# A change to a kernel

A Trainium2 kernel in Tile. Each change is traced through the code before it is run; then its result is given, and at the end why.

## The inputs

From the reference program:

~~~python
kernel_name = 'mk_sandwich_d1_jaxref_r8_fc04b2'
~~~

The reference program's inputs, by name, type and shape:

~~~text
L0_attn_hidden_states: float32 [4, 512, 256]
L0_attn_in_proj_w: float32 [1024, 256]
L0_attn_conv_w: float32 [512, 4]
L0_attn_conv_b: float32 [512]
L0_attn_x_proj_w: float32 [48, 512]
L0_attn_dt_proj_w: float32 [512, 16]
L0_attn_dt_proj_b: float32 [512]
L0_attn_A: float32 [512, 16]
L0_attn_D: float32 [512]
L0_attn_out_proj_w: float32 [256, 512]
L0_ffn_w_router: float32 [256, 16]
L0_ffn_we1: float32 [16, 256, 128]
L0_ffn_we3: float32 [16, 256, 128]
L0_ffn_we2: float32 [16, 128, 256]
L0_ffn_ws1: float32 [256, 512]
L0_ffn_ws3: float32 [256, 512]
L0_ffn_ws2: float32 [512, 256]
~~~

## The kernel

This version passes the check below. Parts that the changes do not touch are left out, as marked.

~~~python
from contextlib import ExitStack
import concourse.bass as bass
import concourse.tile as tile
from concourse import mybir
from concourse.bass import ts
from concourse.masks import make_identity
from concourse._compat import with_exitstack
F32 = mybir.dt.float32
AF = mybir.ActivationFunctionType
ALU = mybir.AluOpType
AX = mybir.AxisListType
P = 128
B, L, D = 4, 512, 256
DI = 512
NS = 16
R = 16
KC = 4
E, H, HS = 16, 128, 512
TOPK = 4
EPS = 1e-5
CD = D // P
CI = DI // P
U = 256
NU = U // P
UB = L // U
N = B * UB
SS = 4
CS = P // SS
SG = NS // SS
CG = P // CS
NJ = 2
CP = CG // NJ
CSL = SG * CP
SLOTS = CI * CSL
YS = 2 * CP
FR = 42
START = 16
CH = HS // H
EX = CH + E
EB = 2
NB = EX // EB
MS = R + 1 + 2 * NS
RINGS = dict(
    x=3, xr=2, xn=1, xn_t=3, xp=3, sig=2, xt=4, gate=2, ssm=2, dt=1, u=2, mv=6, rstd=6,
    tail=4, bt=2, ct=2, xg=2, rep=3, delta=3, h=3, dbx=3, hc=11, yg=2, o=1, xn2=1, xn_t2=2, lg=2,
    cw=2, cw_t=1, w13=3, w2=4, cwb=4, th=2, g=3, q=2, res=1, f=1, y=1, h1=1, h3=1, po=1,
)
SHIFTS = dict(
# ... lines 49 to 71 left out
PATIENCE = dict(
# ... lines 73 to 95 left out
GROUPS = dict(
    fA=(1, "x stats rstd norm transpose evict"),
    fB=(1, "pad0 in tail conv sigmoid silu xg0"),
    fC=(1, "x_proj ssm store_bc dt softplus inputs rep"),
    fD=(1, "gin gsig gate xg1"),
    exps=(SLOTS, "exps"),
# ... lines 102 to 120 left out
GROUP_OF = {kind: (g, per) for g, (per, kinds) in GROUPS.items() for kind in kinds.split()}
def shift_of(name):
    kind = name[0] + str(name[2]) if name[0] == "xg" else name[0]
    g, per = GROUP_OF[kind]
    n = name[1] // per
    return SHIFTS[g][n] if g in SHIFTS else 0.0, PATIENCE[g][n] if g in PATIENCE else 0.1
class Plan:
    ACROSS = {
# ... lines 129 to 134 left out
    OTHER = dict(PE=0.15, DVE=0.15, ACT=0.15, POOL=0.15, SP=0.1)
    LAND, RATE = 2.5, 250.0
    TILED, SWITCH = ("sum", "conv", "x_proj", "dt"), 0.1
    BUSY = dict(POOL=5.35, ACT=0.35, SP=6.0)
    def __init__(self, bufs):
        self.bufs, self.tasks, self.names, self.users = bufs, [], {}, {}
    def add(self, name, eng, dur, rank, fn, deps=(), alloc=(), uses=(), kb=0, done=None):
        shift, patience = shift_of(name)
        rank += shift
# ... lines 144 to 153 left out
    def order(self):
        free, landed, was_tiled = dict(self.BUSY), 0.0, False
        filled = {ring: [] for ring in self.bufs}
        waits = {}
        after = {}
# ... lines 159 to 164 left out
        def seen(d, t):
            across = self.ACROSS[d["eng"]]
            return d["done"] if d["done"] is not None else d["end"] + across.get(t["eng"], self.OTHER[d["eng"]])
        def start(t):
            at = free.get(t["eng"], 0.0)
            for d in t["deps"]:
                at = max(at, seen(d, t))
            for ring, _ in t["alloc"]:
                if len(filled[ring]) >= self.bufs[ring]:
                    for d in self.users[filled[ring][-self.bufs[ring]]]:
                        if "end" not in d:
                            return None
                        if d["eng"] != t["eng"]:
                            at = max(at, seen(d, t))
            return at
        while ready:
            first = [t for t in ready if t["done"] is not None]
            if first:
                t = first[0]
                at = 0.0
            else:
                can = [(at, t) for t in ready for at in (start(t),) if at is not None]
                soonest, t = min(can, key=lambda c: (c[0], c[1]["rank"]))
                at, t = min(
                    (c for c in can if c[1]["eng"] == t["eng"] and c[0] <= soonest + c[1]["patience"]),
                    key=lambda c: (c[1]["rank"], c[1]["at"]),
                )
            ready.remove(t)
            for ring, key in t["alloc"]:
                filled[ring].append(key)
            t["start"] = at
            t["end"] = at + t["dur"]
            if t["eng"] == "PE":
                tiled = t["name"][0] in self.TILED
                t["end"] += self.SWITCH * (tiled != was_tiled)
                was_tiled = tiled
            if t["done"] is not None:
                t["end"] = t["done"]
            else:
                free[t["eng"]] = t["end"]
            if t["kb"] and t["done"] is None:
                landed = max(landed, t["end"]) + t["kb"] / self.RATE
                t["end"] = landed + self.LAND
            if t["done"] is None:
                out.append(t)
            for d in after.get(t["at"], ()):
                waits[d["at"]] -= 1
                if not waits[d["at"]]:
                    ready.append(d)
        left = [t["name"] for t in self.tasks if "end" not in t]
        assert not left, left[:20]
        return out
@with_exitstack
def mamba_then_moe(ctx: ExitStack, tc: tile.TileContext, a: dict, out: bass.AP):
    nc = tc.nc
    V, S, G, T = nc.vector, nc.scalar, nc.gpsimd, nc.tensor
    PSUM = bass.MemoryType.PSUM
    ctx.enter_context(tc.manual_schedule())
    const = ctx.enter_context(tc.tile_pool(name="const", bufs=1))
    stat = ctx.enter_context(tc.tile_pool(name="stat", bufs=6))
    work = ctx.enter_context(tc.tile_pool(name="work", bufs=1))
    dram = ctx.enter_context(tc.tile_pool(name="dram", bufs=N, space=bass.MemoryType.DRAM))
    ps_e = ctx.enter_context(tc.tile_pool(name="ps_e", bufs=RINGS["h"], space=PSUM))
    ps = ctx.enter_context(tc.tile_pool(name="ps", bufs=1, space=PSUM))
    x_in = a["x"].rearrange("b (h i p) d -> p (b h) i d", p=P, i=NU)
    out_v = out.rearrange("b (h i p) d -> p (b h) i d", p=P, i=NU)
    xs, xr = {}, {}
    def load_x(n, what=xs, nm="x"):
        what[n] = work.tile([P, NU, D], F32, name=nm, bufs=RINGS[nm])
        nc.sync.dma_start(out=what[n], in_=x_in[:, n])
    xs[0] = work.tile([P, NU, D], F32, name="x", bufs=3)
    nc.sync.dma_start(out=xs[0][:, 0], in_=x_in[:, 0, 0])
    nc.scalar.dma_start(out=xs[0][:, 1], in_=x_in[:, 0, 1])
    w_in = const.tile([P, CD, 2 * DI], F32, name="w_in")
    w_in_v = a["w_in"].rearrange("(k p) e -> p k e", p=P)
    nc.scalar.dma_start(out=w_in[:, :, 0:DI], in_=w_in_v[:, :, 0:DI])
    chan = const.tile([P, CI, KC + 2], F32, name="chan")
    nc.sync.dma_start(out=chan, in_=a["chan"].rearrange("(c p) k -> p c k", p=P))
    w_x = const.tile([P, CI, P // 2], F32, name="w_x")
    nc.sync.dma_start(out=w_x, in_=a["w_x"].rearrange("(c p) k -> p c k", p=P))
    one_row = const.tile([P, 1], F32, name="one_row")
    nc.sync.dma_start(out=one_row, in_=a["one_row"])
    w_dt = const.tile([P, DI], F32, name="w_dt")
    for h in range(2):
        nc.sync.dma_start(out=w_dt[h * P // 2 : h * P // 2 + R + 1, :], in_=a["w_dt"])
    a_rep = const.tile([P, CI, SG, CG], F32, name="a_rep")
    nc.sync.dma_start(out=a_rep, in_=a["a_rep"])
    nc.scalar.dma_start(out=w_in[:, :, DI:], in_=w_in_v[:, :, DI:])
    rsel = work.tile([P, CG, P], F32, name="w2", bufs=4)
    nc.sync.dma_start(out=rsel, in_=a["rsel"])
    for n in range(1, 3):
        load_x(n)
    w_out = const.tile([P, CI, D], F32, name="w_out")
    nc.sync.dma_start(out=w_out, in_=a["w_out"].rearrange("(c p) d -> p c d", p=P))
    w_r = const.tile([P, CD, E], F32, name="w_r")
    nc.sync.dma_start(out=w_r, in_=a["w_router"].rearrange("(k p) e -> p k e", p=P))
    ident = const.tile([P, P], F32, name="ident")
    make_identity(nc, ident)
    mhalf = const.tile([P, NU], F32, name="mhalf")
    G.memset(mhalf, -0.5)
    zero = const.tile([P, 1], F32, name="zero")
    G.memset(zero, 0.0)
    spare = const.tile([P, 1], F32, name="spare")
    S.activation(spare, zero, AF.Exp)
    def warm(n, bank):
        t = ps.tile([P, P], F32, name=bank)
        for _ in range(n):
            T.matmul(t, ident, ident, start=True, stop=True)
    warm(20, "f")
    sel = const.tile([P, CS], F32, name="sel")
    V.tensor_reduce(sel, ident.rearrange("p (m s) -> p m s", s=SS), AX.X, ALU.add)
    hb = const.tile([P, CI], F32, name="hb")
    V.tensor_scalar(hb, chan[:, :, KC], 0.5, None, ALU.mult)
    ident2 = const.tile([P, P // 2], F32, name="ident2")
    V.tensor_tensor(ident2, ident[:, : P // 2], ident[:, P // 2 :], ALU.add)
    taps = const.tile([P, CI, KC, P // 2], F32, name="taps")
    def make_taps():
        for c in range(CI):
            for k in range(KC):
                V.tensor_scalar_mul(taps[:, c, k, :], ident2, chan[:, c, k : k + 1])
    carry = const.tile([P, CI, SG, CG], F32, name="carry")
    conv_b = [chan[:, c, KC : KC + 1] for c in range(CI)]
    d_skip = [chan[:, c, KC + 1 : KC + 2] for c in range(CI)]
    def stats_of(t):
        st = stat.tile([P, 2, 3], F32, name="st", bufs=RINGS["mv"])
        V.bn_stats(st.rearrange("p i k -> p (i k)"), t.rearrange("p i d -> p d i"))
        return st
    def rstd_of(st, eps=EPS):
        rstd = stat.tile([P, NU], F32, name="rstd")
        off = stat.tile([P, NU], F32, name="off")
        G.tensor_scalar(rstd, st[:, :, 2], 1.0 / D, eps, ALU.mult, ALU.add)
        G.tensor_scalar(off, st[:, :, 1], -1.0, None, ALU.mult)
        G.tensor_tensor(rstd, rstd, mhalf, ALU.pow)
        G.tensor_tensor(off, off, rstd, ALU.mult)
        return off, rstd
    def normalize(dst, srcs, mr):
        for i, s in enumerate(srcs):
            S.activation(
                dst[:, i, :], s, AF.Identity, bias=mr[0][:, i : i + 1], scale=mr[1][:, i : i + 1]
            )
    def tiles_of(t):
        return [t[:, i, :] for i in range(NU)]
    plan = Plan(RINGS)
    add = plan.add
    live, q = {}, {}
    tails = {}
    for n in range(N):
        live[n] = {}
    reps, xgs, ygs, deltas, expo, dbxs, hcs, ys = {}, {}, {}, {}, {}, {}, {}, {}
    def ring(pool, shape, nm):
        return pool.tile(shape, F32, name=nm, bufs=RINGS[nm])
    def new_dram(n):
        u = live[n]
        u["xg"] = dram.tile([CI, P, 2, U], F32, name="xg")
        u["bc"] = dram.tile([2, SS, SG, U], F32, name="bc")
        u["rep"] = dram.tile([CI, P, 2, U], F32, name="rep")
    def to_xg(n, w, m, t):
        nc.sync.dma_start(out=live[n]["xg"][ts(m, 2), :, w].rearrange("j p t -> p j t"), in_=t)
    def to_rep(n, m, w, t):
        nc.sync.dma_start(out=live[n]["rep"][ts(m, 2), :, w].rearrange("j p t -> p j t"), in_=t)
    def in_proj(n, m, bank):
        t = q["in", n, m] = ps.tile([P, 2, U], F32, name=bank)
        for j in range(2):
            for k in range(CD):
                T.matmul(
                    t[:, j, :], w_in[:, k, ts(2 * m + j, P)], q["xn_t", n][:, k, :],
                    start=k == 0, stop=k == CD - 1,
                )
    def conv(n, m, banks):
        t = q["conv", n, m] = [ps.tile([P, U], F32, name=b) for b in banks]
        q["sig", n, m] = ring(work, [P, 2, U], "sig")
        q["xt", n, m] = ring(work, [P, 2, U], "xt")
        half = [slice(r * P // 2, (r + 1) * P // 2) for r in range(2)]
        for k in range(KC):
            for j in range(2):
                for r in range(2):
                    T.matmul(
                        t[j][half[r ^ j], :], taps[half[r], 2 * m + j, k, :],
                        q["pad", n, m][half[r], j, k : k + U], start=k == 0, stop=k == KC - 1,
                    )
    def sigmoid(n, m):
        t = q["sig", n, m]
        for j in range(2):
            S.activation(
                t[:, j, :], q["conv", n, m][j], AF.Tanh,
                scale=0.5, bias=hb[:, 2 * m + j : 2 * m + j + 1],
            )
        S.activation(t, t, AF.Copy, scale=0.5, bias=0.5)
    def silu(n, m):
        t = q["xt", n, m]
        for j in range(2):
            V.scalar_tensor_tensor(
                t[:, j, :], q["conv", n, m][j], conv_b[2 * m + j], q["sig", n, m][:, j, :],
                ALU.add, ALU.mult,
            )
    def x_proj(n, bank, between=lambda c: None):
        t = q["x", n] = ps.tile([P, U // 2], F32, name=bank)
        q["ssm", n] = ring(work, [P, U // 2], "ssm")
        for c in range(CI):
            for h in range(2):
                T.matmul(
                    t[ts(h, P // 2), :], w_x[:, c, :], q["xt", n, c // 2][:, c % 2, ts(h, U // 2)],
                    start=c == 0, stop=c == CI - 1,
                )
            if c % 2:
                between(c)
    def ssm(n):
        S.activation(q["ssm", n], q["x", n], AF.Identity, bias=one_row)
    def store_bc(n):
        dst = live[n]["bc"].rearrange("w s g t -> (w s g) t")
        for h in range(2):
            src = q["ssm", n][h * P // 2 + R + 1 : h * P // 2 + MS, :]
            nc.sync.dma_start(out=dst[:, ts(h, U // 2)], in_=src)
    def dt_proj(n, banks):
        t = q["dt", n] = [ps.tile([P, CI, U // 2], F32, name=b) for b in banks]
        q["sp", n] = ring(work, [P, CI, U], "dt")
        for c in range(CI):
            for h in range(2):
                rows = slice(h * P // 2, h * P // 2 + R + 1)
                T.matmul(
                    t[h][:, c, :], w_dt[rows, ts(c, P)], q["ssm", n][rows, :], start=True, stop=True
                )
    def softplus(n):
        for h in range(2):
            S.activation(q["sp", n][:, :, ts(h, U // 2)], q["dt", n][h], AF.Softplus)
    def load_bc(n):
        for w, nm in enumerate(("bt", "ct")):
            t = live[n][nm] = ring(work, [P, SG, U], nm)
            src = live[n]["bc"][w].rearrange("s g t -> s (g t)").partition_broadcast(CS)
            nc.sync.dma_start(out=t.rearrange("p g t -> p (g t)"), in_=src)
    def load_rep(i):
        t = reps[i] = ring(work, [P, CG, 2, U], "rep")
        for g in range(CG):
            src = live[i // CI]["rep"][i % CI, ts(g, CS)].rearrange("p w t -> p (w t)")
            nc.sync.dma_start(
                out=t[:, g].rearrange("p w t -> p (w t)"),
                in_=src.unsqueeze(1).to_broadcast([CS, SS, 2 * U]),
            )
    def place(k):
        return k // SLOTS, k // CSL % CI, k // CP % SG, k % CP
    def exps(k):
        n, c, g, p = place(k)
        h = expo[k] = ps_e.tile([P, NJ, U], F32, name="h")
        dt = reps[n * CI + c]
        for j in range(NJ):
            m = NJ * p + j
            S.activation(h[:, j, :], dt[:, m, 0, :], AF.Exp, scale=a_rep[:, c, g, m : m + 1])
        for j in range(1, NJ):
            S.copy(h[:, j, 0:1], zero)
    def inputs_of(k, parts=1):
        n, c, g, _ = place(k)
        t = dbxs[k // CP] = ring(work, [P, CG, U], "dbx")
        bt = live[n]["bt"][:, g, :].unsqueeze(1).to_broadcast([P, CG, U])
        for i in range(parts):
            m = ts(i, CG // parts)
            G.tensor_tensor(t[:, m], reps[n * CI + c][:, m, 1, :], bt[:, m], ALU.mult)
        if n % UB:
            G.tensor_tensor(t[:, :, 0], t[:, :, 0], deltas[n * CI + c][:, g, :], ALU.add)
    def first():
        st = stats_of(xs[0])
        rstd = stat.tile([P, NU], F32, name="rstd")
        G.tensor_scalar(rstd, st[:, :, 2], 1.0 / D, EPS, ALU.mult, ALU.add)
        G.tensor_tensor(rstd, rstd, mhalf, ALU.pow)
        xn = ring(work, [P, NU, D], "xn")
        for i in range(NU):
            V.tensor_scalar(
                xn[:, i, :], xs[0][:, i, :], st[:, i, 1:2], rstd[:, i : i + 1],
                ALU.subtract, ALU.mult,
            )
        xn_t = q["xn_t", 0] = ring(work, [P, CD, U], "xn_t")
        for k, nm in enumerate(("f", "h1")):
            t = ps.tile([P, U], F32, name=nm)
            for i in range(NU):
                T.transpose(t[:, ts(i, P)], xn[:, i, ts(k, P)], ident)
            (V.tensor_copy if k else S.copy)(xn_t[:, k, :], t)
        make_taps()
        for m in range(2):
            in_proj(0, m, ("h3", "y")[m])
        for m in range(2):
            xp = q["pad", 0, m] = ring(work, [P, 2, KC - 1 + U], "xp")
            G.memset(xp[:, :, 0 : KC - 1], 0.0)
            copy = V.tensor_copy if m else S.copy
            copy(xp[:, :, KC - 1 :], q["in", 0, m])
            t = tails[1, m] = ring(stat, [P, 2, KC - 1], "tail")
            copy(t, q["in", 0, m][:, :, U - KC + 1 :])
        for m in range(2):
            conv(0, m, (("po", "f"), ("h1", "h3"))[m])
        for m in range(2):
            sigmoid(0, m)
        for m in range(2):
            silu(0, m)
        S.activation(spare, zero, AF.Softplus)
        x_proj(0, "y", lambda c: warm(5 - c, "f"))
        ssm(0)
        store_bc(0)
        rp = reps[0] = ring(work, [P, CG, 2, U], "rep")
        us = [ring(work, [P, 2, U], "u") for m in range(2)]
        dt_proj(0, ("po", "h1"))
        warm(4, "f")
        softplus(0)
        dt = [q["sp", 0][:, ts(m, 2), :] for m in range(2)]
        load_bc(0)
        G.tensor_tensor(us[0][:, 0, :], dt[0][:, 0, :], q["xt", 0, 0][:, 0, :], ALU.mult)
        banks = iter("f h3 y po".split())
        spread = {}
        for h in range(2):
            for w, src in enumerate((dt[0][:, 0, :], us[0][:, 0, :])):
                t = spread[h, w] = ps.tile([P, 2, U], F32, name=next(banks))
                for j in range(2):
                    T.matmul(t[:, j, :], rsel[:, 2 * h + j, :], src, start=True, stop=True)
        for h in range(2):
            for w in range(2):
                V.tensor_copy(rp[:, ts(h, 2), w, :], spread[h, w])
        for i in range(2):
            exps(i)
        inputs_of(0, 2)
        G.tensor_tensor(us[0][:, 1, :], dt[0][:, 1, :], q["xt", 0, 0][:, 1, :], ALU.mult)
        for w, t in enumerate((dt, us)):
            nc.sync.dma_start(out=live[0]["rep"][1, :, w], in_=t[0][:, 1, :])
        load_rep(1)
        inputs_of(CP)
        G.tensor_tensor(us[1], dt[1], q["xt", 0, 1], ALU.mult)
        live[0]["dt and u"] = dt[1], us[1]
    for n in range(N):
        new_dram(n)
    first()
    def did(name, alloc=(), uses=(), eng="SP", end=0.0):
        add(name, eng, 0.0, -1.0, None, (), alloc, uses, done=end)
    did(("x", 0), [("x", ("x", 0))])
    for n in range(1, 3):
        did(("x", n), [("x", ("x", n))])
    did(("evict", 0), [("xn_t", ("xn_t", 0))], eng="ACT")
    for m in range(2):
        did(("tail", 0, m), [("tail", ("tail", 1, m))], eng="ACT")
        did(("silu", 0, m), [("xt", ("xt", 0, m))], eng="DVE")
        did(("inputs", 0, m), [("u", ("u", 0, m))], eng="POOL", end=5.35)
    did(("softplus", 0), [("dt", ("sp", 0))], eng="ACT")
    for w in range(2):
        did(("rep", 0, 0, w), (), [("sp", 0), ("u", 0, 0)], end=6.0)
        add(("rep", 0, 1, w), "SP", 0.6, 3.0 + w, lambda w=w: to_rep(0, 1, w, live[0]["dt and u"][w]),
            [("inputs", 0, 1)] if w else [], (), [("u", 0, 1) if w else ("sp", 0)], 256)
    for m in range(2):
        add(("xg", 0, 0, m), "SP", 0.9, 4.0 + m, lambda m=m: to_xg(0, 0, m, q["xt", 0, m]),
            (), (), [("xt", 0, m)], 256)
    did(("bc", 0), [("bt", ("bt", 0)), ("ct", ("ct", 0))])
    for i in range(2):
        did(("reps", i), [("rep", ("rep", i))])
    for i in range(2):
        did(("exps", i), [("h", ("h", i))], [("rep", 0)], eng="ACT")
        did(("dbx", i), [("dbx", ("dbx", i))], [("rep", 0), ("bt", 0)], eng="POOL")
    HOME = {2: ("h1", "h3")}
    def front(n, at, over):
        banks = HOME.get(n, ("f", "h3"))
        bank = banks[0]
        count = [0]
        def rank():
            count[0] += 1
            return at + over * count[0] / 48
        def key(nm, *m):
            return (nm, n) + m
        def once(name, eng, dur, fn, deps=(), alloc=(), uses=(), kb=0):
            prev = (name[0], n - 1) + name[2:]
            deps = list(deps) + ([prev] if prev in plan.names else [])
            add(name, eng, dur, rank(), fn, deps, alloc, uses, kb)
        mine = {}
        def bank_of(m):
            return banks[m] if 0 < n < 4 else bank
        def banked(name, dur, fn, deps, uses, readers):
            once(name, "PE", dur, fn, deps, [(bank_of(name[2]), ("bank", name))], uses)
        if n:
            if n > 2:
                once(key("x"), "SP", 0.5, lambda: load_x(n), (), [("x", key("x"))], (), 256)
            def stats():
                mine["mv"] = stats_of(xs[n])
            def rstd():
                mine["mr"] = rstd_of(mine["mv"])
            def norm():
                mine["xn"] = ring(work, [P, NU, D], "xn")
                normalize(mine["xn"], tiles_of(xs[n]), mine["mr"])
            def transpose():
                t = mine["t"] = ps.tile([P, CD, U], F32, name=bank)
                q["xn_t", n] = ring(work, [P, CD, U], "xn_t")
                for k in range(CD):
                    for i in range(NU):
                        T.transpose(t[:, k, ts(i, P)], mine["xn"][:, i, ts(k, P)], ident)
            def evict():
                S.copy(q["xn_t", n], mine["t"])
# ... lines 552 to 561 left out
            def pad0(m):
                xp = q["pad", n, m] = ring(work, [P, 2, KC - 1 + U], "xp")
                if n % UB:
                    G.tensor_copy(xp[:, :, 0 : KC - 1], tails.pop((n, m)))
                else:
                    G.memset(xp[:, :, 0 : KC - 1], 0.0)
            def pad(m):
                S.copy(q["pad", n, m][:, :, KC - 1 :], q["in", n, m])
                if (n + 1) % UB:
                    t = tails[n + 1, m] = ring(stat, [P, 2, KC - 1], "tail")
                    S.copy(t, q["in", n, m][:, :, U - KC + 1 :])
# ... lines 573 to 584 left out
            for m in range(2):
                once(key("conv", m), "PE", 1.89, lambda m=m: conv(n, m, banks), [("tail", n, m)],
                     [(b, ("bank", key("conv", m), b)) for b in banks] + [("sig", key("sig", m)), ("xt", key("xt", m))],
                     [key("xp", m)])
                held = [("bank", key("conv", m), b) for b in banks]
                once(key("sigmoid", m), "ACT", 1.4, lambda m=m: sigmoid(n, m), [key("conv", m)],
                     (), held + [key("sig", m)])
                once(key("silu", m), "DVE", 0.78, lambda m=m: silu(n, m), [key("sigmoid", m)],
                     (), held + [key("sig", m), key("xt", m)])
                once(key("xg", 0, m), "SP", 0.6, lambda m=m: to_xg(n, 0, m, q["xt", n, m]),
                     [key("silu", m)], (), [key("xt", m)], 256)
            def inputs(m):
                t = mine["u", m] = ring(work, [P, 2, U], "u")
                G.tensor_tensor(t, q["sp", n][:, ts(m, 2), :], q["xt", n, m], ALU.mult)
            once(key("x_proj"), "PE", 1.02, lambda: x_proj(n, bank), [key("silu", 1), key("silu", 0)],
                 [(bank, ("bank", key("x_proj"))), ("ssm", key("ssm"))], [key("xt", 0), key("xt", 1)])
            once(key("ssm"), "ACT", 0.27, lambda: ssm(n), [key("x_proj")], (),
                 [("bank", key("x_proj")), key("ssm")])
            once(key("store_bc"), "SP", 0.4, lambda: store_bc(n), [key("ssm")], (), [key("ssm")], 32)
            held = [("bank", key("dt"), b) for b in banks]
            once(key("dt"), "PE", 1.09, lambda: dt_proj(n, banks), [key("ssm")],
                 [(b, ("bank", key("dt"), b)) for b in banks] + [("dt", key("sp"))], [key("ssm")])
            once(key("softplus"), "ACT", 3.55, lambda: softplus(n), [key("dt")], (), held + [key("sp")])
            for m in range(2):
                once(key("inputs", m), "POOL", 1.23, lambda m=m: inputs(m), [key("softplus")],
                     [("u", key("u", m))], [key("sp"), key("xt", m)])
                once(key("rep", m, 0), "SP", 0.6, lambda m=m: to_rep(n, m, 0, q["sp", n][:, ts(m, 2), :]),
                     [key("softplus")], (), [key("sp")], 256)
                once(key("rep", m, 1), "SP", 0.6, lambda m=m: to_rep(n, m, 1, mine["u", m]),
                     [key("inputs", m)], (), [key("u", m)], 256)
        def gate_in(m):
            in_proj(n, 2 + m, bank_of(m))
            mine["gsig", m] = ring(work, [P, 2, U], "sig")
            mine["gate", m] = ring(work, [P, 2, U], "gate")
        def gate_sigmoid(m):
            t = mine["gsig", m]
            S.activation(t, q["in", n, 2 + m], AF.Tanh, scale=0.5)
        def gate(m):
            V.scalar_tensor_tensor(
                mine["gate", m], mine["gsig", m], 1.0, q["in", n, 2 + m], ALU.add, ALU.mult
            )
        for m in range(2):
            once(key("gin", m), "PE", 1.73, lambda m=m: gate_in(m), [key("evict")],
                 [(bank_of(m), ("bank", key("gin", m))), ("sig", key("gsig", m)), ("gate", key("gate", m))],
                 [key("xn_t")])
            once(key("gsig", m), "ACT", 0.49, lambda m=m: gate_sigmoid(m), [key("gin", m)],
# ... lines 631 to 640 left out
    def decay0(i):
        t = deltas[i] = ring(stat, [P, SG, CG], "delta")
        dt0 = reps[i][:, :, 0, 0].unsqueeze(1).to_broadcast([P, SG, CG])
        G.tensor_tensor(t, a_rep[:, i % CI], dt0, ALU.mult)
    def decay1(i):
        S.activation(deltas[i], deltas[i], AF.Exp)
    def delta(i):
        G.tensor_tensor(deltas[i], deltas[i], carry[:, i % CI], ALU.mult)
    def scan(k):
        n, c, g, p = place(k)
        h, dbx = expo[k], dbxs[k // CP]
        flat = h.rearrange("p j t -> p (j t)")
        V.tensor_tensor_scan(
            flat, flat, dbx[:, ts(p, NJ), :].rearrange("p j t -> p (j t)"), 0.0, ALU.mult, ALU.add
        )
    def times_c(k):
        n, c, g, p = place(k)
        hc = hcs[k] = ring(work, [P, NJ, U], "hc")
        ct = live[n]["ct"][:, g, :].unsqueeze(1).to_broadcast([P, NJ, U])
        V.tensor_tensor(hc, expo[k], ct, ALU.mult)
    def keep(k):
        n, c, g, p = place(k)
        S.copy(carry[:, c, g, ts(p, NJ)], expo[k][:, :, U - 1])
    def sum_y(k0):
        for k in range(k0, k0 + YS):
            n, c, g, p = place(k)
            if k % CSL == 0:
                ys[n, c] = ps.tile([P, U], F32, name="y")
            for j in range(NJ):
                m = NJ * p + j
                T.matmul(
                    ys[n, c][m * CS : (m + 1) * CS, :], sel, hcs[k][:, j, :],
                    start=g == 0, stop=g == SG - 1,
                )
    def load_xg(i):
        xgs[i] = ring(work, [P, 2, U], "xg")
        nc.sync.dma_start(out=xgs[i], in_=live[i // CI]["xg"][i % CI])
    def close(n, c):
        xg = xgs[n * CI + c]
        V.scalar_tensor_tensor(xg[:, 0, :], xg[:, 0, :], d_skip[c], ys[n, c], ALU.mult, ALU.add)
    def gated_y(n, c):
        xg = xgs[n * CI + c]
        if c % 2 == 0:
            ygs[n, c // 2] = ring(work, [P, 2, U], "yg")
        G.tensor_tensor(ygs[n, c // 2][:, c % 2, :], xg[:, 0, :], xg[:, 1, :], ALU.mult)
    for k in range(N * SLOTS):
        n, c, g, p = place(k)
        i = n * CI + c
        if k % SLOTS == 0 and n:
            add(("bc", n), "SP", 1.2, k - 14, lambda n=n: load_bc(n), [("store_bc", n), ("bc", n - 1)],
                [("bt", ("bt", n)), ("ct", ("ct", n))], (), 1024)
        if k % CSL == 0:
            if i > 1:
# ... lines 694 to 710 left out
        if k % CP == 0 and d > 1:
            add(("dbx", d), "POOL", 2.58 if n % UB else 2.32, k - 3, lambda k=k: inputs_of(k),
                [("reps", i), ("bc", n), ("dbx", d - 1)] + ([("delta", i)] if n % UB else []),
                [("dbx", ("dbx", d))], [("rep", i), ("bt", n)] + ([("delta", i)] if n % UB else []))
        add(("scan", k), "DVE", 1.13, k, lambda k=k: scan(k), [("exps", k), ("dbx", d)], (),
            [("h", k), ("dbx", d)])
# ... lines 717 to 735 left out
    def chain(n):
        z = {}
        bank = "f" if n else "h1"
# ... lines 739 to 741 left out
        def step(nm, eng, dur, fn, deps=(), alloc=(), uses=(), kb=0):
            count[0] += 1
            prev = [(nm, n - 1)] if n else []
            add((nm, n), eng, dur, base + 0.05 * count[0], fn, list(deps) + prev, alloc, uses, kb)
        def own(nm):
            return (nm, n)
        def out_proj(h):
            if h == 0:
                z["o"] = ps.tile([P, NU, D], F32, name=bank)
            for i in range(NU):
                for c in range(2 * h, 2 * h + 2):
                    T.matmul(
                        z["o"][:, i, :], ygs[n, h][:, c % 2, ts(i, P)], w_out[:, c, :],
                        start=c == 0 and i == 0, stop=c == CI - 1, skip_group_check=True,
                    )
        def stats1():
            z["mv"] = stats_of(z["o"])
        def rstd1(eps):
            z["mr"] = rstd_of(z["mv"], eps)
        def norm1():
            z["on"] = ring(work, [P, NU, D], "o")
            normalize(z["on"], tiles_of(z["o"]), z["mr"])
        def add1():
            G.tensor_tensor(xr[n], xr[n], z["on"], ALU.add)
        def stats2():
            z["mv"] = stats_of(xr[n])
        def norm2():
            z["xn"] = ring(work, [P, NU, D], "xn2")
            normalize(z["xn"], tiles_of(xr[n]), z["mr"])
        def transpose():
            t = z["t"] = ps.tile([P, CD, U], F32, name=bank)
            r["xn_t"] = ring(work, [P, CD, U], "xn_t2")
            for k in range(CD):
                for i in range(NU):
                    T.transpose(t[:, k, ts(i, P)], z["xn"][:, i, ts(k, P)], ident)
        def evict():
            S.copy(r["xn_t"], z["t"])
        def router():
            t = z["r"] = ps.tile([P, NU, E], F32, name=bank)
            for i in range(NU):
                for k in range(CD):
                    T.matmul(
                        t[:, i, :], r["xn_t"][:, k, ts(i, P)], w_r[:, k, :],
                        start=k == 0, stop=k == CD - 1,
                    )
        def row(t):
            return t.unsqueeze(2).to_broadcast([P, NU, E])
        def pads():
            z["lg"] = ring(stat, [P, NU, E + TOPK], "lg")
            G.memset(z["lg"][:, :, E:], -1.0)
        def logits():
            z["red"] = stat.tile([P, NU], F32, name="red", bufs=2)
            V.tensor_reduce(z["red"], z["r"], AX.X, ALU.max, negate=True)
        def exp():
            for i in range(NU):
                S.activation(z["lg"][:, i, 0:E], z["r"][:, i, :], AF.Exp, bias=z["red"][:, i : i + 1])
        def choose():
            lg = z["lg"]
            top = stat.tile([P, NU, 8], F32, name="top", bufs=2)
            z["rest"] = stat.tile([P, NU, E + TOPK], F32, name="rest", bufs=2)
            for i in range(NU):
                V.max(top[:, i, :], lg[:, i, 0:E])
            V.memset(top[:, :, TOPK:], -1.0)
            for i in range(NU):
                V.match_replace(z["rest"][:, i, :], top[:, i, :], lg[:, i, :], 0.0)
        def chosen():
            z["cw"] = ring(stat, [P, NU, E], "cw")
            G.tensor_tensor(z["cw"], z["lg"][:, :, 0:E], z["rest"][:, :, 0:E], ALU.subtract)
        def total():
            z["sum"] = stat.tile([P, NU], F32, name="sum", bufs=2)
            V.tensor_reduce(z["sum"], z["cw"], AX.X, ALU.add)
            V.reciprocal(z["sum"], z["sum"])
        def share():
            G.tensor_tensor(z["cw"], z["cw"], row(z["sum"]), ALU.mult)
        def turn():
            t = z["w"] = ps.tile([P, U], F32, name=bank)
            for i in range(NU):
                T.transpose(t[0:E, ts(i, P)], z["cw"][:, i, :], ident)
        def weigh():
            z["cw_t"] = ring(work, [E, U], "cw_t")
            S.mul(z["cw_t"], z["w"][0:E, :], 0.5 * TOPK / (TOPK + 1))
        def store_cw():
            r["cw"] = dram.tile([E, U], F32, name="cwd")
            nc.sync.dma_start(out=r["cw"], in_=z["cw_t"])
        add(("xr", n), "SP", 0.5, base - 6, lambda: load_x(n, xr, "xr"),
            [("xr", n - 1)] if n else [], [("xr", own("xr"))], (), 256)
# ... lines 828 to 853 left out
    def load_w(i):
        weights[i] = ring(work, [P, EB, 2 * D], "w13")
        nc.sync.dma_start(out=weights[i], in_=a["w13"][i % NB])
    def load_w2(i):
        weights2[i] = ring(work, [P, EB, D], "w2")
        nc.sync.dma_start(out=weights2[i], in_=a["w2"][i % NB])
    def load_cw(i):
        n, m = divmod(i, NB)
        t = cws[i] = ring(work, [P, EB, U], "cwb")
        src = routed[n]["cw"][ts(m - CH // EB, EB), :].partition_broadcast(P)
        nc.sync.dma_start(out=t, in_=src)
    def hidden(i, w, nm):
        t = hid[i, w] = ps.tile([P, EB, U], F32, name=nm)
        x = routed[i // NB]["xn_t"]
        for j in range(EB):
            for k in range(CD):
                T.matmul(
                    t[:, j, :], weights[i][:, j, ts(CD * w + k, P)], x[:, k, :],
                    start=k == 0, stop=k == CD - 1,
                )
    def act(i):
        th = hid[i, "th"] = ring(work, [P, EB, U], "th")
        S.activation(th, hid[i, 0], AF.Tanh, scale=0.5)
        t = gs[i] = ring(work, [P, EB, U], "g")
        if i % NB < CH // EB:
            S.mul(t, hid[i, 0], 0.5 / (TOPK + 1))
        else:
            S.copy(t, hid[i, 0])
    def weighted(i):
        G.tensor_tensor(gs[i], gs[i], cws[i], ALU.mult)
    def gated(i):
        t = hid[i, "q"] = ring(work, [P, EB, U], "q")
        V.scalar_tensor_tensor(t, hid[i, "th"], 1.0, hid[i, 1], ALU.add, ALU.mult)
    def product(i):
        G.tensor_tensor(gs[i], gs[i], hid[i, "q"], ALU.mult)
    def down(i):
        n, m = divmod(i, NB)
        if m == 0:
            acc[n] = ps.tile([P, NU, D], F32, name="po")
        for j in range(EB):
            for t in range(NU):
                T.matmul(
                    acc[n][:, t, :], gs[i][:, j, ts(t, P)], weights2[i][:, j, :],
                    start=m == 0 and j == 0 and t == 0, stop=m == NB - 1 and j == EB - 1,
                    skip_group_check=True,
                )
    def experts(n):
        z = {}
        r = routed[n]
        for m in range(NB):
# ... lines 904 to 914 left out
            add(("act", i), "ACT", 0.96, at - 4, lambda i=i: act(i), [("h1", i)],
                [("th", ("th", i)), ("g", ("g", i))], [("h1b", i)])
            add(("h3", i), "PE", 1.73, at + 2 * third, lambda i=i: hidden(i, 1, "h3"),
                [("h1", i)] + before("h3"), [("h3", ("h3b", i))], [("xn_t2", n), ("w13", i)])
            add(("gated", i), "DVE", 0.595, at - 4, lambda i=i: gated(i), [("h3", i), ("act", i)],
                [("q", ("q", i))], [("th", i), ("h3b", i)])
            ready = [("gated", i)]
            if m >= CH // EB:
# ... lines 923 to 932 left out
        def finish():
            z["o"] = ring(work, [P, NU, D], "res")
            S.copy(z["o"], acc[n])
        def stats():
            z["mv"] = stats_of(z["o"])
        def rstd():
            z["mr"] = rstd_of(z["mv"])
        def norm():
            normalize(z["o"], tiles_of(z["o"]), z["mr"])
        def plus():
            G.tensor_tensor(z["o"], z["o"], xr[n], ALU.add)
        def store():
            nc.sync.dma_start(out=out_v[:, n], in_=z["o"])
        def last_rstd():
            st = z["mv"]
            z["rstd"] = stat.tile([P, NU], F32, name="rstd")
            G.tensor_scalar(z["rstd"], st[:, :, 2], 1.0 / D, EPS, ALU.mult, ALU.add)
            G.tensor_tensor(z["rstd"], z["rstd"], mhalf, ALU.pow)
        def last_norm():
            z["o"] = ring(work, [P, NU, D], "res")
            for i in range(NU):
                V.tensor_scalar(
                    z["o"][:, i, :], acc[n][:, i, :], z["mv"][:, i, 1:2], z["rstd"][:, i : i + 1],
                    ALU.subtract, ALU.mult,
                )
        def last_plus(i):
            G.tensor_tensor(z["o"][:, i, :], z["o"][:, i, :], xr[n][:, i, :], ALU.add)
        def last_store(i):
            (S if i else nc.sync).dma_start(out=out_v[:, n, i, :], in_=z["o"][:, i, :])
        at = SLOTS * (n + 2) + START
        if n == N - 1:
            z["o"] = None
            add(("fstats", n), "DVE", 0.6, at, lambda: z.update(mv=stats_of(acc[n])),
                [("down", n * NB + NB - 1)], [("mv", ("mv3", n))], [("po", n)])
            add(("frstd", n), "POOL", 0.95, at, last_rstd, [("fstats", n)],
                [("rstd", ("rstd3", n))], [("mv3", n)])
            add(("fnorm", n), "DVE", 0.65, at, last_norm, [("frstd", n)],
                [("res", ("res", n))], [("mv3", n), ("rstd3", n), ("po", n)])
            for i in range(NU):
                add(("fadd", n, i), "POOL", 0.62, at, lambda i=i: last_plus(i), [("fnorm", n)], (),
                    [("res", n), ("xr", n)])
                add(("fstore", n, i), "ACT" if i else "SP", 0.5, at, lambda i=i: last_store(i),
                    [("fadd", n, i)], (), [("res", n)], 128)
            return
        add(("fin", n), "ACT", 0.48, at - 4, finish, [("down", n * NB + NB - 1)], [("res", ("res", n))],
            [("po", n)])
        add(("fstats", n), "DVE", 0.61, at, stats, [("fin", n)], [("mv", ("mv3", n))], [("res", n)])
        add(("frstd", n), "POOL", 1.4, at, rstd, [("fstats", n)], [("rstd", ("rstd3", n))], [("mv3", n)])
        add(("fnorm", n), "ACT", 1.0, at, norm, [("frstd", n)], (), [("rstd3", n), ("res", n)])
        add(("fadd", n), "POOL", 1.23, at, plus, [("fnorm", n)], (), [("res", n), ("xr", n)])
        add(("fstore", n), "SP", 0.5, at, store, [("fadd", n)], (), [("res", n)], 256)
    for n in range(N):
        chain(n)
        experts(n)
    end, early = 0.0, True
    for t in plan.order():
        if t["eng"] == "PE":
            early = early and t["name"] != ("down", 0)
            spare_n = int((t["start"] - end - 0.4) / 0.22)
            if early and spare_n > 1:
                warm(spare_n, "po")
            end = t["end"]
        t["fn"]()
def kernel(**inputs):
    import numpy as np
    import concourse.bacc as bacc
    from concourse.bass_utils import run_bass_kernel_spmd
    v = {k: np.asarray(x) for k, x in inputs.items()}
    m, f = "L0_attn_", "L0_ffn_"
    order = np.arange(DI).reshape(CI, 2, P // 2)
    order[1::2] = order[1::2, ::-1]
    order = order.reshape(DI)
    w_in = v[m + "in_proj_w"]
    w_in = np.concatenate([w_in[:DI], w_in[DI:][order]])
    w_x = v[m + "x_proj_w"][:, order]
    arrays = {
        "x": v[m + "hidden_states"],
        "w_in": w_in.T,
        "w_x": np.concatenate(
            [w_x[:R], np.zeros((1, DI), np.float32)]
            + [w.reshape(SG, SS, DI).transpose(1, 0, 2).reshape(NS, DI)
               for w in (w_x[R : R + NS], w_x[R + NS :])]
            + [np.zeros((P // 2 - MS, DI), np.float32)]
        ).T,
        "one_row": np.tile(np.eye(P // 2, 1, -R, dtype=np.float32), (2, 1)),
        "w_dt": np.concatenate([v[m + "dt_proj_w"].T, v[m + "dt_proj_b"][None]])[:, order],
        "w_out": v[m + "out_proj_w"].T[order],
        "a_rep": v[m + "A"][order].reshape(CI, CG, CS, SG, SS).transpose(2, 4, 0, 3, 1).reshape(P, CI, SG, CG),
        "chan": np.concatenate(
            [
                v[m + "conv_w"],
                v[m + "conv_b"][order, None],
                v[m + "D"][order, None],
            ],
            axis=1,
        ),
    }
    p = np.arange(P)
    arrays["rsel"] = (
        np.arange(P)[:, None, None] == CS * np.arange(CG)[:, None] + p // SS
    ).astype(np.float32)
    arrays["w_router"] = v[f + "w_router"]
    def up(w, ws):
        w = np.concatenate([ws.reshape(D, CH, H).transpose(1, 0, 2), w])
        return w.reshape(EX, CD, P, H).transpose(0, 2, 1, 3).reshape(EX, P, CD * H)
    w13 = np.concatenate([up(v[f + "we1"], v[f + "ws1"]), up(v[f + "we3"], v[f + "ws3"])], axis=2)
    w2 = np.concatenate([v[f + "ws2"].reshape(CH, H, D), v[f + "we2"]])
    arrays["w13"] = w13.reshape(NB, EB, P, 2 * D).transpose(0, 2, 1, 3)
    arrays["w2"] = w2.reshape(NB, EB, P, D).transpose(0, 2, 1, 3)
    arrays = {k: np.ascontiguousarray(x) for k, x in arrays.items()}
    nc = bacc.Bacc("TRN2", target_bir_lowering=False, num_devices=1)
    aps = {
        k: nc.dram_tensor(f"in_{k}", x.shape, mybir.dt.from_np(x.dtype), kind="ExternalInput").ap()
        for k, x in arrays.items()
    }
    out = nc.dram_tensor("out_x", (B, L, D), F32, kind="ExternalOutput").ap()
    with tile.TileContext(nc) as tc:
        mamba_then_moe(tc, aps, out)
    r = run_bass_kernel_spmd(nc, [{f"in_{k}": x for k, x in arrays.items()}], core_ids=[0])
    return r.results[0]["out_x"]
~~~

## The check

Each version is built for the chip and then run in the instruction-level simulator with its race detector on. The run must end, and the outputs must be finite and agree with the reference within bounds. A version can fail by a data race, a semaphore race, a deadlock, NaN or inf, wrong values, a read of memory that it has not written, or a refusal by the build. The simulator fills memory that was never written with NaN and refuses most reads of bytes that still belong to an earlier tile. Tile gives a tile its slot at its first write; tiles of one tag take their slots in the order in which the code first writes them, while other ready work may be reordered; a deadlock over slots is found when the kernel is built.

## Change 1, to the kernel above

~~~diff
--- before.py
+++ after.py
@@ -252,6 +252,8 @@
     nc.scalar.dma_start(out=w_in[:, :, DI:], in_=w_in_v[:, :, DI:])
     rsel = work.tile([P, CG, P], F32, name="w2", bufs=4)
     nc.sync.dma_start(out=rsel, in_=a["rsel"])
+    bsel = work.tile([P, P], F32, name="q", bufs=RINGS["q"])
+    nc.sync.dma_start(out=bsel, in_=a["bsel"])
     for n in range(1, 3):
         load_x(n)
     w_out = const.tile([P, CI, D], F32, name="w_out")
@@ -411,10 +413,10 @@
             S.activation(h[:, j, :], dt[:, m, 0, :], AF.Exp, scale=a_rep[:, c, g, m : m + 1])
         for j in range(1, NJ):
             S.copy(h[:, j, 0:1], zero)
-    def inputs_of(k, parts=1):
+    def inputs_of(k, parts=1, b=None):
         n, c, g, _ = place(k)
         t = dbxs[k // CP] = ring(work, [P, CG, U], "dbx")
-        bt = live[n]["bt"][:, g, :].unsqueeze(1).to_broadcast([P, CG, U])
+        bt = (live[n]["bt"][:, g, :] if b is None else b).unsqueeze(1).to_broadcast([P, CG, U])
         for i in range(parts):
             m = ts(i, CG // parts)
             G.tensor_tensor(t[:, m], reps[n * CI + c][:, m, 1, :], bt[:, m], ALU.mult)
@@ -449,10 +451,14 @@
             copy(t, q["in", 0, m][:, :, U - KC + 1 :])
         for m in range(2):
             conv(0, m, (("po", "f"), ("h1", "h3"))[m])
-        for m in range(2):
-            sigmoid(0, m)
-        for m in range(2):
-            silu(0, m)
+        sigmoid(0, 0)
+        silu(0, 0)
+        sig = q["sig", 0, 1]
+        for j in range(2):
+            S.activation(sig[:, j, :], q["conv", 0, 1][j], AF.Tanh, scale=0.5, bias=hb[:, 2 + j : 3 + j])
+        V.tensor_scalar(sig[:, 0, :], sig[:, 0, :], 0.5, 0.5, ALU.mult, ALU.add)
+        S.activation(sig[:, 1, :], sig[:, 1, :], AF.Copy, scale=0.5, bias=0.5)
+        silu(0, 1)
         S.activation(spare, zero, AF.Softplus)
         x_proj(0, "y", lambda c: warm(5 - c, "f"))
         ssm(0)
@@ -460,7 +466,13 @@
         rp = reps[0] = ring(work, [P, CG, 2, U], "rep")
         us = [ring(work, [P, 2, U], "u") for m in range(2)]
         dt_proj(0, ("po", "h1"))
-        warm(4, "f")
+        b0 = ps.tile([P, U], F32, name="f")
+        for h in range(2):
+            rows = slice(h * P // 2, h * P // 2 + MS)
+            T.matmul(b0[:, ts(h, U // 2)], bsel[rows, :], q["ssm", 0][rows, :], start=True, stop=True)
+        first_b = ring(work, [P, U], "th")
+        V.tensor_copy(first_b, b0)
+        warm(2, "y")
         softplus(0)
         dt = [q["sp", 0][:, ts(m, 2), :] for m in range(2)]
         load_bc(0)
@@ -477,7 +489,7 @@
                 V.tensor_copy(rp[:, ts(h, 2), w, :], spread[h, w])
         for i in range(2):
             exps(i)
-        inputs_of(0, 2)
+        inputs_of(0, 2, first_b)
         G.tensor_tensor(us[0][:, 1, :], dt[0][:, 1, :], q["xt", 0, 0][:, 1, :], ALU.mult)
         for w, t in enumerate((dt, us)):
             nc.sync.dma_start(out=live[0]["rep"][1, :, w], in_=t[0][:, 1, :])
@@ -1031,6 +1043,8 @@
     arrays["rsel"] = (
         np.arange(P)[:, None, None] == CS * np.arange(CG)[:, None] + p // SS
     ).astype(np.float32)
+    row = np.arange(P)[:, None] % (P // 2) - (R + 1)
+    arrays["bsel"] = ((row >= 0) & (row == SG * (p % SS))).astype(np.float32)
     arrays["w_router"] = v[f + "w_router"]
     def up(w, ws):
         w = np.concatenate([ws.reshape(D, CH, H).transpose(1, 0, 2), w])
~~~

### Trace

1. Hunks in order.
 (a) `bsel`, [128,128] F32, tag "q" (bufs 2), is loaded on SP from a new input.
 (b) `inputs_of` gains `b`, which replaces the `live[n]["bt"][:, g, :]` slice.
 (c) Sigmoid and silu are reordered for m=0 and m=1. The 0.5x+0.5 step of m=1 is split between VectorE (j=0) and ScalarE (j=1).
 (d) `warm(4, "f")` goes. `b0` [128,256] in bank "f" is written by two matmuls, copied to `first_b` (tag "th", bufs 2), and followed by `warm(2, "y")`.
 (e) `inputs_of(0, 2, first_b)`.
 (f) The host builds `bsel`.

2. Hunk (a): does the early tenant of tag "q" upset the ring or the space? It needs 128*4 = 512 B per partition, while the later `q` tile [P, EB, U] needs 2*256*4 = 2048 B, so the slot size does not grow. The tag sequence becomes bsel, q0, q1, q2: q1 waits for bsel's release, and q2 for q0's. The only readers of bsel are the two matmuls in `first()`, which is traced before the planned tasks, so the release cannot depend on a later q. The Python dict `q` is separate from the tag string. `aps` is built from every key of `arrays`, so `a["bsel"]` exists. No cycle and no growth.

3. Hunk (f): are the selected rows right? CS = 128//4 = 32, SG = 4, and MS = 16+1+32 = 49. The host orders B by `reshape(SG, SS, DI).transpose(1, 0, 2)`, so ssm row 17 + s*4 + g holds state (s, g). For g=0 these are rows 17, 21, 25, 29. `row = p%64 - 17` must equal `SG * (p % SS)`, which is 0, 4, 8 or 12 for column p. `load_bc` broadcasts "s g t" over CS outer copies, so partition p has s = p%4. The two agree. The shapes (128,1) and (128,) broadcast to (128,128). Row 64+17 and onward serves h=1, whose ssm half holds times 128..255, as in `store_bc`. The values match `bt[:, 0, :]`.

4. Hunk (c): `hb[:, 2 + j : 3 + j]` is `2*m+j` at m=1, as in `sigmoid`. `q["sig", 0, 1]` was created in `conv(0, 1, ...)` and is first written by the Tanh. VectorE then reads sig[:,0,:] in SBUF in place, at the same address with no offset overlap, and ScalarE handles sig[:,1,:]. `silu(0, 1)` reads both. Tile tracks the RAW edges ACT→DVE, and DVE→DVE as well. `silu(0,0)` reads only m=0's tiles, which `sigmoid(0, 0)` has finished writing. The arithmetic is unchanged: 0.5*tanh+0.5.

5. Hunk (d), bank lifetimes. Bank "f" last carried the `warm(5 - c, "f")` tiles inside `x_proj`, and before that conv j=1 of m=0, read by sigmoid and silu. b0 therefore finds the slot released by instructions already issued. After b0, "f" is next claimed by `spread[0, 0]` (`"f h3 y po"`), which must wait for `V.tensor_copy(first_b, b0)`. That copy precedes the spread copies on VectorE, so no circular wait arises. `warm(2, "y")` takes "y" after `ssm(0)` read x_proj's tile, then `spread[1, 0]` takes it. No deadlock here.

6. Hunk (d), operands. For h=0, `rows` = 0..48; for h=1, 64..112. lhsT is [49,128], rhs [49,128] and the output [128,128] F32. Starts 0 and 64 are legal row positions, and 49 rows occupy the two 32-row groups starting there. Every byte read exists: ssm rows 49..63 are not even touched, and bsel is fully loaded. b0 columns 0..127 and 128..255 are both written, so the copy reads no stale byte.

7. Do the two `start=True` matmuls disturb each other's accumulation? The second clears the has_written bits of the whole bank but not its data, and neither group accumulates further. No value is lost this way.

8. Can these two matmuls be in flight together in one bank? b0 has 256*4 = 1024 B per partition, so it is a single PSUM tile in one 2 KiB bank. h=0 uses array rows 0..63 and h=1 rows 64..127: two different row tiles. Both have M=128, so both write all four quadrants. The Trainium skill's PSUM page says that different row tiles are not able to access the same bank at the same time, that software must synchronize them, and that two such writes of one tiling mode into one bank × quadrant raise the collision. Its tensor-engine page says that matmuls on distinct row groups run concurrently, starting about 4 ns apart. In-order start and finish thus do not keep their writes apart.

9. Is there something between them that orders them? The loop body is only `T.matmul(b0[:, ts(h, U // 2)], bsel[rows, :], q["ssm", 0][rows, :], start=True, stop=True)`. Both wait on the same producers (`ssm(0)` and the bsel load), and the second carries no wait on the first. Tile gives two TensorE instructions in one bank queue order only, which it states does not suffice across row tiles; its advice is to give each row tile its own PSUM tile. Disjoint columns do not help, since the unit is bank × quadrant.

10. The neighbouring code for comparison. `dt_proj` uses the same half split but writes `t[h]`, one bank per row half. `conv` writes `half[r ^ j]` in `t[j]`, so two row tiles sharing a bank land in different partition halves, hence different quadrants. `x_proj` contracts over all 128 rows. Only b0 puts two row tiles into the same bank and the same quadrants. The suspicion stands.

11. Hunk (e) and tag "th". first_b needs 1024 B against 2048 B for `th`. th0 takes the other slot and th1 waits for first_b's release by GpSimd in `inputs_of(0, ...)`, issued in `first()`. GpSimd reads first_b in SBUF, not b0 in PSUM. place(0) gives g=0, matching the selected rows, and `inputs_of(CP)` with CP=2 is g=1 and still reads live bt. The `n % UB` branch is skipped at n=0. The left-out parts of `add`, `front`, `chain` and `experts` do not enter into this.

12. Weighing: values, slots, space and reads of fresh memory close. The one fault is the pair of unordered row-tiled writes into b0, back to back with no wait, near the start of the kernel and in every run. The forecast is a data race of the PSUM bank-conflict kind at the b0 matmuls. The remaining doubt is whether the check flags two TensorE writes at disjoint columns.

Verdict before the run: it fails with a data race (chance of passing: 12 in 100).

### Result

The version failed with a data race.

~~~text
PsumBankConflict: PSUM bank conflict (core 0): PE WRITE(f_307) and the earlier PE WRITE(f_307) both use PSUM bank 3, partitions 0-31, and nothing orders them: the earlier instruction is PE instruction #87 and engine PE is only synchronized with PE instructions through #78. PSUM collision: two Tensor Engine matmuls from different row tiles (stationary operands at SBUF partitions 0 and 64, tiling mode 64x128) write the same PSUM bank quadrant (partitions 0-127 and 0-127) without ordering. The PE array runs different row tiles of one tiling mode concurrently; on trn2 this is NRT error 1004 (PSUM_COLLISION) at 4 or more fp32 columns per matmul and silently wrong sums at 1-2 columns.
Prior Instruction I-308 :  PE Matmult wait:S[PE_49]>=78 out=[dt.float32@f_307_set:[[256, 128], [1, 128]]] in=[dt.float32@ssm_273_set:[[128, 49], [1, 128]], dt.float32@q_93_set:[[128, 49], [1, 128]]] start_tensor_calc=True stop_tensor_calc=True tile_size=(64, 128) tile_position=(0, 0) 
Current Instruction I-309 :  PE Matmult out=[dt.float32@f_307_set+128:[[256, 128], [1, 128]]] in=[dt.float32@ssm_273_set+8192:[[128, 49], [1, 128]], dt.float32@q_93_set+8192:[[128, 49], [1, 128]]] start_tensor_calc=True stop_tensor_calc=True tile_size=(64, 128) tile_position=(64, 0)  update:S[PE_49]+=2
~~~

## Trying a fix

Steps 8 to 10 found this: `f_307` is `b0`, PE #87 is I-308 with the row tile at partition 0, and I-309 at partition 64 writes bank 3 too, with PE synchronized only through #78. Each row half needs its own bank, as `dt_proj` gives it.

~~~diff
--- before.py
+++ after.py
@@ -467,10 +467,11 @@
         us = [ring(work, [P, 2, U], "u") for m in range(2)]
         dt_proj(0, ("po", "h1"))
-        b0 = ps.tile([P, U], F32, name="f")
+        b0 = [ps.tile([P, U // 2], F32, name=b) for b in ("f", "h3")]
         for h in range(2):
             rows = slice(h * P // 2, h * P // 2 + MS)
-            T.matmul(b0[:, ts(h, U // 2)], bsel[rows, :], q["ssm", 0][rows, :], start=True, stop=True)
+            T.matmul(b0[h], bsel[rows, :], q["ssm", 0][rows, :], start=True, stop=True)
         first_b = ring(work, [P, U], "th")
-        V.tensor_copy(first_b, b0)
+        for h in range(2):
+            V.tensor_copy(first_b[:, ts(h, U // 2)], b0[h])
         warm(2, "y")
         softplus(0)
~~~

The two row tiles now write the live tiles of tags "f" and "h3", so they share no bank. "h3" was last read by `silu(0, 1)`, and its next tenant, `spread[0, 1]`, waits for the second copy. No tag or bank is added, and the copies fill all 256 columns of `first_b`. The remaining risk is a second fault that stopped simulation hid; the traced rings and values show none. Chance of passing: 92 in 100.

The patched version passed the check.

The run confirms that separate banks for the two row halves clear the conflict and that the values still agree in the simulator; the patched version was not run on a chip. The patch cures the fault, and the early B tile stays. It gives up one copy for two, and `spread[0, 1]` now waits for the copy out of "h3". No other printed place puts two row tiles into one bank quadrant with only queue order between them.

## Why change 1 failed

The deciding rule is in the Trainium skill's PSUM page and repeated in the message: different row tiles of one tiling mode must not write one bank quadrant unordered. By that page, disjoint columns do not separate them. Before the change the place held only `warm(4, "f")`, whose matmuls contract over all 128 rows, so no row tiles met there.

A run on a chip would be harmed too: at 128 columns the page gives error 1004. The chip was not run.

The trace in hindsight. Steps 8 and 9 decided it. The recounts hold: MS = 49, B rows 17, 21, 25, 29, b0 1024 B, CP = 2. Step 9 has one loose phrase, "Both wait on the same producers": the two share producers in the code, but the only wait printed is I-308's on S[PE_49], the count of PE's own instructions, and I-309 prints none. The finding is unaffected.

Step 10's contrast with `conv` and `dt_proj` stands in the code, and the `dt_proj` form is what the patched version takes over. The result settles step 12's doubt: disjoint columns are flagged. The patched version keeps the sigmoid split, the `th` tile, the `q` tag and the host's `bsel`, and its pass supports steps 2, 3, 4 and 11 in the simulator only. No deciding step rested on left-out lines.

To carry over. When matmuls of one tiling mode slice their contraction rows at different start partitions, check that the outputs of those row tiles do not share a PSUM bank and quadrant, unless synchronization beyond queue order keeps the writes apart; disjoint columns and queue order alone do not protect them.
